# A change to a kernel

A Trainium2 kernel in Tile for eight cores. Each change is traced through the code before it is run; then its result is given, and at the end why.

## The inputs

From the reference program:

~~~python
kernel_name = 'mk_xattn_ffn_d1_seqx_r2_380688'
~~~

The reference program's inputs, by name, type and shape, before any split over the cores:

~~~text
x: bfloat16 [8, 512, 1024]
ctx_512: bfloat16 [8, 512, 256]
L0_ffn_select_weight: bfloat16 [8, 1024, 8]
L0_ffn_select_mean_diff: bfloat16 [8, 1024]
L0_ffn_imp_center: bfloat16 [8]
L0_ffn_imp_slope: bfloat16 [8]
L0_ffn_lora_update: bfloat16 [8, 1024, 8]
L0_ffn_lora_degen: bfloat16 [8, 1024, 8]
L0_ffn_bias_w: bfloat16 [8, 1024]
L0_ffn_debias_w: bfloat16 [8, 1024]
~~~

## The kernel

This version passes the check below.

~~~python
from contextlib import ExitStack
import concourse.bass as bass
from concourse import mybir
from concourse.kernels.custom_comms.operand import get_peer_info
from concourse.libnrt import ArmIdentity
BF = mybir.dt.bfloat16
F32 = mybir.dt.float32
ALU = mybir.AluOpType
ACTF = mybir.ActivationFunctionType
AX = mybir.AxisListType
ET = mybir.EngineType
E = 1024
EPS = 1e-5
SCALE = 1.0 / (32.0 ** 0.5)
CHUNKS = [(0, 1), (128, 1), (256, 1), (384, 1)]
def input_shard_spec():
    s = (("core_a", "core_b", "hbm"), None, None)
    return {"x": s, "ctx_512": s}
def chip(arm):
    base = int(arm) - int(arm) % 8
    by_rank = {a.logical % 8: a.pa for a in (ArmIdentity(base + j, n=512) for j in range(8))}
    return [by_rank[r] for r in range(8)]
def kernel(tc, ins, outs):
    nc = tc.nc
    x, ctx = ins["x"], ins["ctx_512"]
    out = outs[0]
    st = ExitStack()
    const = st.enter_context(tc.sbuf_pool(name="const", bufs=1))
    work = st.enter_context(tc.sbuf_pool(name="work", bufs=3))
    ptp = st.enter_context(tc.sbuf_pool(name="ptp", bufs=8))
    ps_s = st.enter_context(tc.psum_pool(name="ps_s", bufs=3))
    ps_o = st.enter_context(tc.psum_pool(name="ps_o", bufs=1))
    ps_m = st.enter_context(tc.psum_pool(name="ps_m", bufs=1))
    x_sb = [const.tile([128, E], BF, name=f"x_sb{i}") for i in range(4)]
    c_sb = const.tile([128, 4, 256], BF, name="c_sb")
    nc.sync.dma_start(out=x_sb[0][:, 0:512], in_=x[0, 0:128, 0:512])
    nc.scalar.dma_start(out=x_sb[0][:, 512:1024], in_=x[0, 0:128, 512:1024])
    nc.sync.dma_start(out=c_sb[:], in_=ctx[0].rearrange("(p c) e -> p c e", p=128))
    for qc in range(1, 4):
        nc.sync.dma_start(out=x_sb[qc][:], in_=x[0, qc * 128:(qc + 1) * 128, :])
    w_raw = const.tile([128, 8, 4, 16], BF, name="w_raw")
    u_raw = const.tile([128, 8, 4, 16], BF, name="u_raw")
    g_raw = const.tile([128, 8, 4, 16], BF, name="g_raw")
    mdb = const.tile([24, E], BF, name="mdb")
    dgT = const.tile([72, E], BF, name="dgT")
    nc.sync.dma_start(out=mdb[0:8, :], in_=ins["L0_ffn_select_mean_diff"][:, :])
    nc.sync.dma_start(out=mdb[8:16, :], in_=ins["L0_ffn_debias_w"][:, :])
    nc.sync.dma_start(out=mdb[16:24, :], in_=ins["L0_ffn_bias_w"][:, :])
    for t_, nm in ((w_raw, "L0_ffn_select_weight"), (u_raw, "L0_ffn_lora_update"), (g_raw, "L0_ffn_lora_degen")):
        nc.sync.dma_start(out=t_[:].rearrange("p n j r -> p (n j) r"),
                          in_=ins[nm].ap().rearrange("n (j p b) s -> p (n j) (b s)", j=4, b=2))
    cen_b = const.tile([128, 8], BF, name="cen_b")
    slp_b = const.tile([128, 8], BF, name="slp_b")
    nc.sync.dma_start(out=cen_b[:], in_=ins["L0_ffn_imp_center"].ap().rearrange("(o n) -> o n", o=1).broadcast_to([128, 8]))
    nc.sync.dma_start(out=slp_b[:], in_=ins["L0_ffn_imp_slope"].ap().rearrange("(o n) -> o n", o=1).broadcast_to([128, 8]))
    xres = []
    for ci, (t0, s) in enumerate(CHUNKS):
        if s == 1:
            xres.append(x_sb[ci])
            continue
        n, fs = 128 // s, E // s
        xr = const.tile([128, fs], BF, name=f"xr{ci}")
        for i in range(s):
            nc.sync.dma_start(out=xr[i * n:(i + 1) * n, :], in_=x[0, t0:t0 + n, i * fs:(i + 1) * fs])
        xres.append(xr)
    ident = const.tile([128, 128], BF, name="ident")
    nc.gpsimd.memset(ident[:], 1.0)
    nc.gpsimd.affine_select(out=ident[:], in_=ident[:], compare_op=ALU.is_equal, fill=0.0, base=0,
                            pattern=[[-1, 128]], channel_multiplier=1)
    mhalf = const.tile([128, 1], F32, name="mhalf")
    nc.gpsimd.memset(mhalf[:], -0.5)
    zed = const.tile([128, 256], BF, name="zed")
    nc.vector.memset(zed[:], 0.0)
    kT = const.tile([128, 2, 4, 128], BF, name="kT")
    v_sb = const.tile([128, 4, 8, 33], BF, name="v_sb")
    nc.gpsimd.memset(v_sb[:], 1.0)
    qT = [const.tile([128, 8, 128], BF, name=f"qT{i}") for i in range(4)]
    def rstd(ve):
        rs = work.tile([128, 1], F32, tag="rs", name="rs")
        nc.gpsimd.tensor_tensor(out=rs[:], in0=ve[:], in1=mhalf[:], op=ALU.pow)
        return rs
    def prep_q(c):
        stt = work.tile([128, 2, 6], F32, tag="bst", name="bst")
        for hf in range(2):
            nc.vector.bn_stats(out=stt[:, hf, :], in_=x_sb[c][:, hf * 512:(hf + 1) * 512])
            if c and not hf:
                yield
        mv = work.tile([128, 2], F32, tag="mv", name="mv")
        nc.vector.bn_aggr(out=mv[:], in_=stt[:])
        ve = work.tile([128, 1], F32, tag="ve", name="ve")
        nc.vector.tensor_scalar_add(ve[:], mv[:, 1:2], EPS)
        rs = rstd(ve)
        yield
        q = [None, None]
        def norm(half):
            q[half] = work.tile([128, 4, 4, 32], BF, tag=f"q{half}", name="q")
            nc.vector.tensor_scalar(
                out=q[half][:].rearrange("p g v d -> p v g d"),
                in0=x_sb[c][:, half * 512:(half + 1) * 512].rearrange("p (v g d) -> p v g d", v=4, g=4),
                scalar1=mv[:, 0:1], scalar2=rs[:, 0:1], op0=ALU.subtract, op1=ALU.mult)
        def trans(half):
            pq = ps_m.tile([128, 4, 128], BF, tag="m", name="pq")
            for g in range(4):
                nc.tensor.transpose(pq[:, g, :], q[half][:, g].rearrange("p v d -> p (v d)"), ident[:])
            nc.vector.tensor_copy(qT[c][:, half * 4:half * 4 + 4, :], pq[:])
        if c == 0:
            norm(0)
            trans(0)
            norm(1)
            yield
            trans(1)
            yield
            return
        yield
        norm(0)
        norm(1)
        yield
        yield
        trans(0)
        yield
        trans(1)
        yield
    pk = [ps_s.tile([128, 4, 128], BF, tag="s", name=f"pk{i}") for i in range(2)]
    pw = ps_s.tile([128, 256], F32, tag="s", name="pw")
    def warm(k):
        for _ in range(k):
            nc.tensor.matmul(pw[:], lhsT=zed[:, 0:128], rhs=zed[:], start=True, stop=True)
    def prep_k(half):
        for t in range(4):
            nc.tensor.transpose(pk[half][:, t, :], c_sb[:, t, half * 128:(half + 1) * 128], ident[:])
    def copy_k(half, copy):
        copy(kT[:, half], pk[half][:])
    wall = const.tile([128, 8, 8, 17], BF, name="wall")
    crow = const.tile([2, 136], BF, name="crow")
    ones2 = const.tile([2, 128], BF, name="ones2")
    nc.vector.memset(ones2[:], 1.0)
    cen_s = const.tile([128, 8], F32, name="cen_s")
    blk = {}
    def prep_ffn():
        nc.gpsimd.tensor_copy(wall[:, :, :, 0:8].rearrange("p k n s -> p n k s"),
                              w_raw[:].rearrange("p n j (b s) -> p n (j b) s", b=2))
        yield
        pm = ps_m.tile([128, 8, 24], BF, tag="m", name="pm")
        mv_ = mdb[:].rearrange("n (j p b) -> n j b p", j=4, b=2)
        for kb in range(8):
            nc.tensor.transpose(pm[:, kb, :], mv_[:, kb // 2, kb % 2, :], ident[0:24, 0:24])
        mdT = const.tile([128, 8, 24], BF, name="mdT")
        nc.vector.tensor_copy(mdT[:], pm[:])
        yield
        nc.gpsimd.tensor_scalar(out=wall[:, :, :, 8], in0=mdT[:, :, 0:8], scalar1=-2.0, scalar2=None, op0=ALU.mult)
        nc.gpsimd.tensor_copy(wall[:, :, :, 9:17].rearrange("p k n s -> p n k s"),
                              u_raw[:].rearrange("p n j (b s) -> p n (j b) s", b=2))
        msk = const.tile([16, 8, 17], F32, name="msk")
        nc.gpsimd.memset(msk[:], -1.0)
        nc.gpsimd.memset(msk[:, :, 8:9], -0.5)
        yield
        nc.gpsimd.affine_select(out=msk[:, :, 0:9], in_=msk[:, :, 0:9], compare_op=ALU.is_equal, fill=0.0, base=0,
                                pattern=[[-1, 8], [0, 9]], channel_multiplier=1)
        nc.gpsimd.affine_select(out=msk[:, :, 9:17], in_=msk[:, :, 9:17], compare_op=ALU.is_equal, fill=0.0, base=-8,
                                pattern=[[-1, 8], [0, 8]], channel_multiplier=1)
        ones16 = const.tile([16, 2], F32, name="ones16")
        nc.gpsimd.memset(ones16[:], 1.0)
        yield
        gal = const.tile([128, 8, 8, 9], BF, name="gal")
        nc.gpsimd.tensor_copy(gal[:, :, :, 0:8].rearrange("p k n h -> p n k h"),
                              g_raw[:].rearrange("p n j (b h) -> p n (j b) h", b=2))
        nc.gpsimd.tensor_copy(gal[:, :, :, 8], mdT[:, :, 16:24])
        yield
        yield
        pc = ps_m.tile([16, 8, 17], F32, tag="m", name="pc")
        for kb in range(8):
            nc.tensor.matmul(pc[:].rearrange("p n s -> p (n s)"), lhsT=mdT[:, kb, 0:16],
                             rhs=wall[:, kb].rearrange("p n s -> p (n s)"), start=(kb == 0), stop=(kb == 7))
        cm = const.tile([16, 8, 17], F32, name="cm")
        nc.vector.tensor_tensor(out=cm[:], in0=pc[:], in1=msk[:], op=ALU.mult)
        yield
        yield
        pb = ps_m.tile([2, 136], F32, tag="m", name="pb")
        nc.tensor.matmul(pb[:], lhsT=ones16[:], rhs=cm[:].rearrange("p n s -> p (n s)"), start=True, stop=True)
        chi = const.tile([2, 136], BF, name="chi")
        nc.vector.tensor_copy(chi[:], pb[:])
        nc.vector.scalar_tensor_tensor(out=crow[:], in0=chi[:], scalar=selrow[:, 0:1], in1=pb[:],
                                       op0=ALU.mult, op1=ALU.add)
        yield
        for hf in range(2):
            pd = ps_m.tile([72, 4, 128], BF, tag="m", name="pd")
            for kk in range(4):
                nc.tensor.transpose(pd[:, kk, :], gal[:, hf * 4 + kk].rearrange("p n h -> p (n h)"), ident[:])
            nc.vector.tensor_copy(dgT[:, hf * 512:hf * 512 + 512].rearrange("h (j p b) -> h j b p", j=2, b=2),
                                  pd[:].rearrange("h (j b) p -> h j b p", b=2))
            yield
        nc.gpsimd.tensor_tensor(out=cen_s[:], in0=cen_b[:], in1=slp_b[:], op=ALU.mult)
        for s in sorted({s_ for _, s_ in CHUNKS if s_ > 1}):
            n = 128 // s
            b = const.tile([128, 128], F32, name=f"blk{s}")
            nc.gpsimd.memset(b[:], 0.0)
            for dl in range(-(s - 1), s):
                nc.gpsimd.affine_select(out=b[:], in_=b[:], compare_op=ALU.not_equal, fill=1.0 / s, base=dl * n,
                                        pattern=[[-1, 128]], channel_multiplier=1)
                yield
            blk[s] = b
        yield
    prio = const.tile([128, 8], F32, name="prio")
    nc.gpsimd.iota(prio[:], pattern=[[-1, 8]], base=8, channel_multiplier=0, allow_small_or_imprecise_dtypes=True)
    selrow = const.tile([2, 1], F32, name="selrow")
    nc.gpsimd.iota(selrow[:], pattern=[[0, 1]], base=0, channel_multiplier=-1, allow_small_or_imprecise_dtypes=True)
    NCH = len(CHUNKS)
    za = [const.tile([128, 8, 9], F32, name=f"za{ci}") for ci in range(NCH)]
    for ci in range(NCH):
        nc.vector.memset(za[ci][:, :, 8:9], 1.0)
    x2 = [const.tile([128, E // s], F32, name=f"x2_{ci}") for ci, (t0, s) in enumerate(CHUNKS)]
    gat = [const.tile([128, 8, E // s], BF, name=f"gat{ci}") for ci, (t0, s) in enumerate(CHUNKS)]
    bst2 = [const.tile([128, 2 // s, 6], F32, name=f"bst2_{ci}") for ci, (t0, s) in enumerate(CHUNKS)]
    class Round:
        def __init__(self, ci, half, gp, left):
            self.ci, self.half, self.gp, self.left, self.po = ci, half, gp, left, None
    def groups():
        for ci, (t0, s) in enumerate(CHUNKS):
            if s == 1:
                for half in range(2):
                    for gp in range(2):
                        r = Round(ci, half, gp, 2)
                        for gi in range(2):
                            yield ci, r, half, gp * 2 + gi, 1
            else:
                for gp in range(2):
                    r = Round(ci, 0, gp, 2)
                    for half in range(2):
                        yield ci, r, half, gp * 2, 2
    def qk_exp(u):
        ci, r, half, g0, ng = u
        t0, s = CHUNKS[ci]
        n = 128 // s
        qc, off = t0 // 128, t0 % 128
        sc = [ps_s.tile([128, 2, 4, ng, n], F32, tag="s", name="sc") for _ in range(2)]
        for t in range(4):
            for kvl in range(4):
                b = kvl * 32
                nc.tensor.matmul(sc[kvl // 2][:, kvl % 2, t], lhsT=kT[b:b + 32, half, t, :],
                                 rhs=qT[qc][b:b + 32, half * 4 + g0:half * 4 + g0 + ng, off:off + n],
                                 start=True, stop=True, tile_position=(b, 0))
        pts = []
        for i in range(2):
            pt = ptp.tile([128, 2, 4, ng, n], BF, tag="pt", name="pt")
            nc.scalar.activation(out=pt[:].rearrange("p a b c d -> p (a b c d)"),
                                 in_=sc[i][:].rearrange("p a b c d -> p (a b c d)"), func=ACTF.Exp, scale=SCALE)
            pts.append(pt)
        return pts
    def pv(u, pts):
        ci, r, half, g0, ng = u
        t0, s = CHUNKS[ci]
        n = 128 // s
        if r.po is None:
            r.po = ps_o.tile([128, 8, 33], F32, tag="o", name="po")
        part = half if s == 2 else 0
        for kvl in range(4):
            for gi in range(ng):
                slot = kvl * 2 + (g0 + gi) % 2
                for t in range(4):
                    nc.tensor.matmul(r.po[part * n:part * n + n, slot, :], lhsT=pts[kvl // 2][:, kvl % 2, t, gi, :],
                                     rhs=v_sb[:, t, half * 4 + kvl, :], start=(t == 0), stop=(t == 3),
                                     tile_position=(0, part * n))
        r.left -= 1
        if r.left:
            return None
        rc = work.tile([128, 8], F32, tag="rc", name="rc")
        nc.vector.reciprocal(rc[:], r.po[:, :, 32])
        on = work.tile([128, 8, 32], F32, tag="on", name="on")
        nc.vector.tensor_tensor(out=on[:], in0=r.po[:, :, 0:32],
                                in1=rc[:].unsqueeze(2).broadcast_to([128, 8, 32]), op=ALU.mult)
        def fv(ap):
            hb = r.half * 512
            return ap[:, hb:hb + 512].rearrange("p (k g d) -> p k g d", k=4, g=2)[:, :, r.gp, :]
        eng = nc.vector if ci == len(CHUNKS) - 1 else nc.gpsimd
        eng.tensor_tensor(out=fv(x2[ci]), in0=fv(xres[ci]), in1=on[:].rearrange("p (k g) d -> p k (g d)", g=2),
                          op=ALU.add)
        if r.gp == 0:
            return None
        def stats():
            nc.vector.bn_stats(out=bst2[ci][:, r.half, :], in_=x2[ci][:, r.half * 512:r.half * 512 + 512])
        return stats
    tail = [False]
    lock = [None]
    def pst(shape, dt, name):
        if tail[0]:
            return ps_s.tile(shape, dt, tag="s", name=name)
        return ps_m.tile(shape, dt, tag="m", name=name)
    def ffn(ci, cc):
        t0, s = CHUNKS[ci]
        n, fs, nb = 128 // s, E // s, 8 // s
        mv = work.tile([128, 2], F32, tag="mv2", name="mv2")
        nc.vector.bn_aggr(out=mv[:], in_=bst2[ci][:])
        ve = work.tile([128, 1], F32, tag="ve2", name="ve2")
        if s == 1:
            mean = mv[:, 0:1]
            nc.vector.tensor_scalar_add(ve[:], mv[:, 1:2], EPS)
        else:
            nc.vector.scalar_tensor_tensor(out=mv[:, 1:2], in0=mv[:, 0:1], scalar=mv[:, 0:1], in1=mv[:, 1:2],
                                           op0=ALU.mult, op1=ALU.add)
            yield
            pmv = pst([128, 2], F32, "pmv")
            nc.tensor.matmul(pmv[:], lhsT=blk[s][:], rhs=mv[:], start=True, stop=True)
            mvc = work.tile([128, 2], F32, tag="mvc", name="mvc")
            nc.vector.tensor_copy(mvc[:], pmv[:])
            mean = mvc[:, 0:1]
            nc.vector.scalar_tensor_tensor(out=ve[:], in0=mvc[:, 0:1], scalar=mvc[:, 0:1], in1=mvc[:, 1:2],
                                           op0=ALU.mult, op1=ALU.subtract)
            nc.vector.tensor_scalar(out=ve[:], in0=ve[:], scalar1=-1.0, scalar2=EPS, op0=ALU.mult, op1=ALU.add)
        rs = rstd(ve)
        hh = work.tile([128, 1], F32, tag="hh", name="hh")
        nc.vector.reciprocal(hh[:], ve[:])
        nc.vector.tensor_scalar(out=hh[:], in0=hh[:], scalar1=-E * EPS, scalar2=float(E), op0=ALU.mult, op1=ALU.add)
        yield
        yield
        h = work.tile([128, fs], BF, tag="h", name="h")
        nc.vector.tensor_scalar(out=h[:], in0=x2[ci][:], scalar1=mean, scalar2=rs[:, 0:1],
                                op0=ALU.subtract, op1=ALU.mult)
        yield
        yield
        hv = h[:].rearrange("t (j p b) -> t j b p", p=128, b=2)
        hT = work.tile([128, nb, 128], BF, tag="hT", name="hT")
        for l0 in range(0, nb, 4):
            ph = pst([128, 4, 128], BF, "ph")
            for lb in range(l0, l0 + 4):
                nc.tensor.transpose(ph[:, lb - l0, :], hv[:, lb // 2, lb % 2, :], ident[:])
            nc.vector.tensor_copy(hT[:, l0:l0 + 4], ph[:])
            yield
        pr = pst([128, 8, 17], F32, "pr")
        lock[0] = ci
        for i in range(s):
            nc.tensor.matmul(pr[i * n:i * n + n].rearrange("p n s -> p (n s)"), lhsT=ones2[:, 0:n], rhs=crow[:],
                             start=True, stop=False, tile_position=(0, i * n))
        for kb in range(8):
            src, lb = kb // nb, kb % nb
            for i in range(s):
                nc.tensor.matmul(pr[i * n:i * n + n].rearrange("p n s -> p (n s)"),
                                 lhsT=hT[:, lb, src * n:src * n + n],
                                 rhs=wall[:, kb].rearrange("p n s -> p (n s)"), start=False, stop=(kb == 7),
                                 tile_position=(0, i * n))
            if kb == 3 and not tail[0]:
                yield
        df = work.tile([128, 8, 8], F32, tag="df", name="df")
        nc.vector.tensor_copy(df[:], pr[:, :, 0:8])
        den = work.tile([128, 8], F32, tag="den", name="den")
        nc.vector.tensor_scalar_add(den[:], pr[:, :, 8], hh[:, 0:1])
        nc.vector.tensor_copy(za[ci][:, :, 0:8], pr[:, :, 9:17])
        lock[0] = None
        yield
        nc.vector.tensor_tensor(out=df[:], in0=df[:], in1=df[:], op=ALU.mult)
        nc.vector.reciprocal(den[:], den[:])
        num = work.tile([128, 8], F32, tag="num", name="num")
        nc.vector.tensor_reduce(out=num[:], in_=df[:], axis=AX.X, op=ALU.add)
        nc.vector.tensor_tensor(out=den[:], in0=den[:], in1=slp_b[:], op=ALU.mult)
        nc.vector.tensor_tensor(out=num[:], in0=num[:], in1=den[:], op=ALU.mult)
        nc.vector.tensor_tensor(out=num[:], in0=num[:], in1=cen_s[:], op=ALU.subtract)
        yield
        yield
        ez = work.tile([128, 8], F32, tag="ez", name="ez")
        nc.scalar.activation(out=ez[:], in_=num[:], func=ACTF.Exp, scale=-1.0)
        yield
        yield
        dd = work.tile([128, 8], F32, tag="dd", name="dd")
        nc.vector.tensor_scalar_add(dd[:], ez[:], 1.0)
        dm = work.tile([128, 1], F32, tag="dm", name="dm")
        nc.vector.tensor_reduce(out=dm[:], in_=dd[:], axis=AX.X, op=ALU.min)
        oh = work.tile([128, 8], F32, tag="oh", name="oh")
        nc.vector.scalar_tensor_tensor(out=oh[:], in0=dd[:], scalar=dm[:, 0:1], in1=prio[:],
                                       op0=ALU.is_equal, op1=ALU.mult)
        gm = work.tile([128, 1], F32, tag="gm", name="gm")
        nc.vector.reciprocal(gm[:], dm[:])
        cm = work.tile([128, 1], F32, tag="cm", name="cm")
        nc.vector.tensor_reduce(out=cm[:], in_=oh[:], axis=AX.X, op=ALU.max)
        om = work.tile([128, 1], F32, tag="om", name="om")
        nc.gpsimd.tensor_scalar(out=om[:], in0=gm[:], scalar1=-1.0, scalar2=1.0, op0=ALU.mult, op1=ALU.add)
        dg = work.tile([128, 128], BF, tag="dg", name="dg")
        nc.gpsimd.tensor_scalar(out=dg[:], in0=ident[:], scalar1=om[:, 0:1], scalar2=None, op0=ALU.mult)
        nc.vector.tensor_scalar(out=oh[:], in0=oh[:], scalar1=cm[:, 0:1], scalar2=gm[:, 0:1],
                                op0=ALU.is_equal, op1=ALU.mult)
        z = work.tile([128, 72], BF, tag="z", name="z")
        nc.vector.tensor_tensor(out=z[:].rearrange("p (n s) -> p n s", s=9), in0=za[ci][:],
                                in1=oh[:].unsqueeze(2).broadcast_to([128, 8, 9]), op=ALU.mult)
        yield
        yield
        pz = pst([72, n], BF, "pz")
        nc.tensor.transpose(pz[:], z[0:n, :], ident[0:n, 0:n])
        zT = work.tile([72, n], BF, tag="zT", name="zT")
        nc.vector.tensor_copy(zT[:], pz[:])
        yield
        y = gat[ci]
        for c0 in range(0, fs, 512):
            w = min(512, fs)
            pf = pst([128, w], F32, "pf")
            for i in range(s):
                nc.tensor.matmul(pf[i * n:i * n + n, :], lhsT=zT[:], rhs=dgT[:, i * fs + c0:i * fs + c0 + w],
                                 start=True, stop=False, tile_position=(0, i * n))
            nc.tensor.matmul(pf[:], lhsT=dg[:], rhs=h[:, c0:c0 + w], start=False, stop=True)
            nc.vector.tensor_tensor(out=y[:, 0, c0:c0 + w], in0=pf[:], in1=x2[ci][:, c0:c0 + w], op=ALU.add)
            yield
        for arm in tc.SwitchCoreId([ET.Pool], n=256):
            rank = arm.logical % 8
            pas = chip(arm)
            if rank == 0:
                cc.wait_entry_barrier(synchronizes=[y[:, 1:8, :]])
                cc.wait_inc(cc.sems[ci], sum(get_peer_info(pas[r], pas[0]).peer_dma_mask.bit_count()
                                             for r in range(1, 8)), acquire=[y[:, 1:8, :]])
            else:
                p = get_peer_info(arm.pa, pas[0])
                cc.remote_dma(y[:, rank, :], y[:, 0, :], remote_sem=cc.sems[ci], pid=p.peer_pid,
                              routing_id=p.peer_routing_id, dma_engine_mask=p.peer_dma_mask)
        for arm in tc.SwitchCoreId([ET.SP], n=256):
            if arm.logical % 8 == 0:
                for i in range(s):
                    nc.sync.dma_start(out=out[:, t0:t0 + n, i * fs:(i + 1) * fs].rearrange("r t f -> t r f"),
                                      in_=y[i * n:i * n + n, :, :])
        yield
    with tc.collective(replica_groups=[list(range(8))], shared_outs=[g[:, 1:8, :] for g in gat], sems=NCH) as cc:
        lanes = {"w": [], "q": []}
        def step(key):
            if lock[0] is not None and lock[0] != key:
                return
            while lanes.get(key):
                try:
                    next(lanes[key][0])
                    return
                except StopIteration:
                    lanes[key].pop(0)
            lanes.pop(key, None)
        man = tc.manual_schedule(engines={ET.PE, ET.Activation, ET.DVE, ET.Pool})
        man.__enter__()
        pq0 = prep_q(0)
        next(pq0)
        warm(9)
        prep_k(0)
        copy_k(0, nc.scalar.copy)
        nc.gpsimd.tensor_copy(v_sb[:, :, :, 0:32], c_sb[:].rearrange("p c (k d) -> p c k d", d=32))
        prep_k(1)
        copy_k(1, nc.scalar.copy)
        next(pq0)
        lanes["w"] += [prep_ffn()]
        lanes["q"] += [pq0, prep_q(1)]
        us = list(groups())
        D = 2
        pts = []
        last = {}
        for k, u in enumerate(us):
            last[u[0]] = k
        todo = []
        for k in range(len(us) + D):
            if k < len(us):
                pts.append(qk_exp(us[k]))
            else:
                tail[0] = True
            if k in (9, 17):
                lanes["q"] = [prep_q(2 if k == 9 else 3)]
            f = pv(us[k - D], pts[k - D]) if k >= D else None
            for rr in range(2):
                for key in list(lanes):
                    if key != "q" or rr == 0:
                        step(key)
                if rr == 0:
                    for g_ in todo:
                        g_()
                    todo = [f] if f else []
            if k >= D:
                ci = us[k - D][0]
                if last[ci] == k - D:
                    for g_ in todo:
                        g_()
                    todo = []
                    lanes[ci] = [ffn(ci, cc)]
            if k == len(us) - 1:
                man.__exit__(None, None, None)
        while lanes:
            for key in list(lanes):
                step(key)
    st.close()
~~~

## The check

Each version is built for the chip and then run in the instruction-level simulator with its race detector on. The run must end, and the outputs must be finite and agree with the reference within bounds. A version can fail by a data race, a semaphore race, a deadlock, NaN or inf, wrong values, a read of memory that it has not written, or a refusal by the build. The simulator fills memory that was never written with NaN and refuses most reads of bytes that still belong to an earlier tile. Tile gives a tile its slot at its first write; tiles of one tag take their slots in the order in which the code first writes them, while other ready work may be reordered; a deadlock over slots is found when the kernel is built.

## Change 1, to the kernel above

~~~diff
--- before.py
+++ after.py
@@ -12,6 +12,7 @@
 E = 1024
 EPS = 1e-5
 SCALE = 1.0 / (32.0 ** 0.5)
+KMAX2 = (75.0 / (32.0 * SCALE)) ** 2
 CHUNKS = [(0, 1), (128, 1), (256, 1), (384, 1)]
 def input_shard_spec():
     s = (("core_a", "core_b", "hbm"), None, None)
@@ -34,8 +35,8 @@
     x_sb = [const.tile([128, E], BF, name=f"x_sb{i}") for i in range(4)]
     c_sb = const.tile([128, 4, 256], BF, name="c_sb")
     nc.sync.dma_start(out=x_sb[0][:, 0:512], in_=x[0, 0:128, 0:512])
-    nc.scalar.dma_start(out=x_sb[0][:, 512:1024], in_=x[0, 0:128, 512:1024])
-    nc.sync.dma_start(out=c_sb[:], in_=ctx[0].rearrange("(p c) e -> p c e", p=128))
+    nc.scalar.dma_start(out=c_sb[:], in_=ctx[0].rearrange("(p c) e -> p c e", p=128))
+    nc.sync.dma_start(out=x_sb[0][:, 512:1024], in_=x[0, 0:128, 512:1024])
     for qc in range(1, 4):
         nc.sync.dma_start(out=x_sb[qc][:], in_=x[0, qc * 128:(qc + 1) * 128, :])
     w_raw = const.tile([128, 8, 4, 16], BF, name="w_raw")
@@ -130,6 +131,76 @@
             nc.tensor.transpose(pk[half][:, t, :], c_sb[:, t, half * 128:(half + 1) * 128], ident[:])
     def copy_k(half, copy):
         copy(kT[:, half], pk[half][:])
+    blk4 = const.tile([128, 4], BF, name="blk4")
+    nc.gpsimd.memset(blk4[:], 1.0)
+    nc.gpsimd.affine_select(out=blk4[:], in_=blk4[:], compare_op=ALU.is_ge, fill=0.0, base=0,
+                            pattern=[[-32, 4]], channel_multiplier=1)
+    nc.gpsimd.affine_select(out=blk4[:], in_=blk4[:], compare_op=ALU.is_ge, fill=0.0, base=31,
+                            pattern=[[32, 4]], channel_multiplier=-1)
+    ksq = [const.tile([128, 4, 128], BF, name=f"ksq{i}") for i in range(2)]
+    unsafe = const.tile([1, 1], mybir.dt.int32, name="unsafe")
+    def k_norms():
+        nrm = ps_s.tile([128, 2, 4, 4], F32, tag="s", name="nrm")
+        for half in range(2):
+            for t in range(4):
+                nc.tensor.matmul(nrm[:, half, t, :], lhsT=ksq[half][:, t, :], rhs=blk4[:], start=True, stop=True)
+        m1 = work.tile([128, 1], BF, tag="m1", name="m1")
+        nc.vector.tensor_reduce(out=m1[:], in_=nrm[:].rearrange("p a b c -> p (a b c)"), axis=AX.X, op=ALU.max)
+        pm1 = ps_s.tile([1, 128], BF, tag="s", name="pm1")
+        nc.tensor.transpose(pm1[:], m1[:], ident[:])
+        m2 = work.tile([1, 1], F32, tag="m2", name="m2")
+        nc.vector.tensor_reduce(out=m2[:], in_=pm1[:], axis=AX.X, op=ALU.max)
+        nc.vector.tensor_scalar(out=unsafe[:], in0=m2[:], scalar1=KMAX2, scalar2=None, op0=ALU.is_gt)
+    def exact_attention():
+        for c in range(4):
+            stt = work.tile([128, 2, 6], F32, tag="bst", name="bst")
+            for hf in range(2):
+                nc.vector.bn_stats(out=stt[:, hf, :], in_=x_sb[c][:, hf * 512:(hf + 1) * 512])
+            mv = work.tile([128, 2], F32, tag="mv", name="mv")
+            nc.vector.bn_aggr(out=mv[:], in_=stt[:])
+            ve = work.tile([128, 1], F32, tag="ve", name="ve")
+            nc.vector.tensor_scalar_add(ve[:], mv[:, 1:2], EPS)
+            rs = rstd(ve)
+            for half in range(2):
+                q = work.tile([128, 4, 4, 32], BF, tag=f"q{half}", name="q")
+                nc.vector.tensor_scalar(
+                    out=q[:].rearrange("p g v d -> p v g d"),
+                    in0=x_sb[c][:, half * 512:(half + 1) * 512].rearrange("p (v g d) -> p v g d", v=4, g=4),
+                    scalar1=mv[:, 0:1], scalar2=rs[:, 0:1], op0=ALU.subtract, op1=ALU.mult)
+                pq = ps_m.tile([128, 4, 128], BF, tag="m", name="pq")
+                for g in range(4):
+                    nc.tensor.transpose(pq[:, g, :], q[:, g].rearrange("p v d -> p (v d)"), ident[:])
+                qx = work.tile([128, 4, 128], BF, tag="qx", name="qx")
+                nc.vector.tensor_copy(qx[:], pq[:])
+                for g in range(4):
+                    for kvl in range(4):
+                        b, kv = kvl * 32, half * 4 + kvl
+                        sx = ps_s.tile([128, 512], F32, tag="s", name="sx")
+                        nc.tensor.matmul(sx[:], lhsT=qx[b:b + 32, g, :],
+                                         rhs=kT[b:b + 32, half].rearrange("p c k -> p (c k)"),
+                                         start=True, stop=True, tile_position=(b, 0))
+                        nm = work.tile([128, 1], F32, tag="nm", name="nm")
+                        nc.vector.tensor_reduce(out=nm[:], in_=sx[:], axis=AX.X, op=ALU.max)
+                        nc.vector.tensor_scalar(out=nm[:], in0=nm[:], scalar1=-SCALE, scalar2=None, op0=ALU.mult)
+                        px = work.tile([128, 4, 128], BF, tag="px", name="px")
+                        nc.scalar.activation(out=px[:].rearrange("p c k -> p (c k)"), in_=sx[:], func=ACTF.Exp,
+                                             scale=SCALE, bias=nm[:, 0:1])
+                        pp = ps_m.tile([128, 4, 128], BF, tag="m", name="pp")
+                        for t in range(4):
+                            nc.tensor.transpose(pp[:, t, :], px[:, t, :], ident[:])
+                        pxT = work.tile([128, 4, 128], BF, tag="pxT", name="pxT")
+                        nc.vector.tensor_copy(pxT[:], pp[:])
+                        ox = ps_o.tile([128, 33], F32, tag="o", name="ox")
+                        for t in range(4):
+                            nc.tensor.matmul(ox[:], lhsT=pxT[:, t, :], rhs=v_sb[:, t, kv, :],
+                                             start=(t == 0), stop=(t == 3))
+                        rx = work.tile([128, 1], F32, tag="rx", name="rx")
+                        nc.vector.reciprocal(rx[:], ox[:, 32:33])
+                        xc = x_sb[c][:, kv * 128 + g * 32:kv * 128 + g * 32 + 32]
+                        nc.vector.scalar_tensor_tensor(out=xc, in0=ox[:, 0:32], scalar=rx[:, 0:1], in1=xc,
+                                                       op0=ALU.mult, op1=ALU.add)
+        nc.vector.memset(kT[:], 0.0)
+        nc.vector.memset(v_sb[:, :, :, 0:32], 0.0)
     wall = const.tile([128, 8, 8, 17], BF, name="wall")
     crow = const.tile([2, 136], BF, name="crow")
     ones2 = const.tile([2, 128], BF, name="ones2")
@@ -209,7 +280,8 @@
     for ci in range(NCH):
         nc.vector.memset(za[ci][:, :, 8:9], 1.0)
     x2 = [const.tile([128, E // s], F32, name=f"x2_{ci}") for ci, (t0, s) in enumerate(CHUNKS)]
-    gat = [const.tile([128, 8, E // s], BF, name=f"gat{ci}") for ci, (t0, s) in enumerate(CHUNKS)]
+    PIECES = [[(0, E)]] * (NCH - 1) + [[(c0, 256) for c0 in range(0, E, 256)]]
+    gat = [[const.tile([128, 8, w], BF, name=f"gat{ci}_{c0}") for c0, w in PIECES[ci]] for ci in range(NCH)]
     bst2 = [const.tile([128, 2 // s, 6], F32, name=f"bst2_{ci}") for ci, (t0, s) in enumerate(CHUNKS)]
     class Round:
         def __init__(self, ci, half, gp, left):
@@ -386,34 +458,34 @@
         zT = work.tile([72, n], BF, tag="zT", name="zT")
         nc.vector.tensor_copy(zT[:], pz[:])
         yield
-        y = gat[ci]
-        for c0 in range(0, fs, 512):
-            w = min(512, fs)
-            pf = pst([128, w], F32, "pf")
-            for i in range(s):
-                nc.tensor.matmul(pf[i * n:i * n + n, :], lhsT=zT[:], rhs=dgT[:, i * fs + c0:i * fs + c0 + w],
-                                 start=True, stop=False, tile_position=(0, i * n))
-            nc.tensor.matmul(pf[:], lhsT=dg[:], rhs=h[:, c0:c0 + w], start=False, stop=True)
-            nc.vector.tensor_tensor(out=y[:, 0, c0:c0 + w], in0=pf[:], in1=x2[ci][:, c0:c0 + w], op=ALU.add)
-            yield
-        for arm in tc.SwitchCoreId([ET.Pool], n=256):
-            rank = arm.logical % 8
-            pas = chip(arm)
-            if rank == 0:
-                cc.wait_entry_barrier(synchronizes=[y[:, 1:8, :]])
-                cc.wait_inc(cc.sems[ci], sum(get_peer_info(pas[r], pas[0]).peer_dma_mask.bit_count()
-                                             for r in range(1, 8)), acquire=[y[:, 1:8, :]])
-            else:
-                p = get_peer_info(arm.pa, pas[0])
-                cc.remote_dma(y[:, rank, :], y[:, 0, :], remote_sem=cc.sems[ci], pid=p.peer_pid,
-                              routing_id=p.peer_routing_id, dma_engine_mask=p.peer_dma_mask)
-        for arm in tc.SwitchCoreId([ET.SP], n=256):
-            if arm.logical % 8 == 0:
-                for i in range(s):
-                    nc.sync.dma_start(out=out[:, t0:t0 + n, i * fs:(i + 1) * fs].rearrange("r t f -> t r f"),
-                                      in_=y[i * n:i * n + n, :, :])
-        yield
-    with tc.collective(replica_groups=[list(range(8))], shared_outs=[g[:, 1:8, :] for g in gat], sems=NCH) as cc:
+        for pi, (c0, w) in enumerate(PIECES[ci]):
+            y = gat[ci][pi]
+            for c1 in range(0, w, 512):
+                w1 = min(w, 512)
+                pf = pst([128, w1], F32, "pf")
+                nc.tensor.matmul(pf[:], lhsT=zT[:], rhs=dgT[:, c0 + c1:c0 + c1 + w1], start=True, stop=False)
+                nc.tensor.matmul(pf[:], lhsT=dg[:], rhs=h[:, c0 + c1:c0 + c1 + w1], start=False, stop=True)
+                nc.vector.tensor_tensor(out=y[:, 0, c1:c1 + w1], in0=pf[:], in1=x2[ci][:, c0 + c1:c0 + c1 + w1],
+                                        op=ALU.add)
+                yield
+            sem = cc.sems[ci + pi]
+            for arm in tc.SwitchCoreId([ET.Pool], n=256):
+                rank = arm.logical % 8
+                pas = chip(arm)
+                if rank == 0:
+                    cc.wait_entry_barrier(synchronizes=[y[:, 1:8, :]])
+                    cc.wait_inc(sem, sum(get_peer_info(pas[r], pas[0]).peer_dma_mask.bit_count()
+                                         for r in range(1, 8)), acquire=[y[:, 1:8, :]])
+                else:
+                    p = get_peer_info(arm.pa, pas[0])
+                    cc.remote_dma(y[:, rank, :], y[:, 0, :], remote_sem=sem, pid=p.peer_pid,
+                                  routing_id=p.peer_routing_id, dma_engine_mask=p.peer_dma_mask)
+            for arm in tc.SwitchCoreId([ET.SP], n=256):
+                if arm.logical % 8 == 0:
+                    nc.sync.dma_start(out=out[:, t0:t0 + n, c0:c0 + w].rearrange("r t f -> t r f"), in_=y[:])
+        yield
+    with tc.collective(replica_groups=[list(range(8))], shared_outs=[g[:, 1:8, :] for gs in gat for g in gs],
+                       sems=sum(len(p) for p in PIECES)) as cc:
         lanes = {"w": [], "q": []}
         def step(key):
             if lock[0] is not None and lock[0] != key:
@@ -434,8 +506,14 @@
         copy_k(0, nc.scalar.copy)
         nc.gpsimd.tensor_copy(v_sb[:, :, :, 0:32], c_sb[:].rearrange("p c (k d) -> p c k d", d=32))
         prep_k(1)
+        for hf in range(2):
+            nc.scalar.activation(out=ksq[hf][:], in_=pk[hf][:], func=ACTF.Square)
         copy_k(1, nc.scalar.copy)
         next(pq0)
+        k_norms()
+        flag = nc.values_load(unsafe[0:1, 0:1], engines={ET.PE, ET.Activation, ET.DVE, ET.Pool}, min_val=0, max_val=1)
+        with tc.If(flag > 0, preferred_fallthrough_block=False):
+            exact_attention()
         lanes["w"] += [prep_ffn()]
         lanes["q"] += [pq0, prep_q(1)]
         us = list(groups())
@@ -452,15 +530,15 @@
                 tail[0] = True
             if k in (9, 17):
                 lanes["q"] = [prep_q(2 if k == 9 else 3)]
+            for key in list(lanes):
+                if key != "q":
+                    step(key)
             f = pv(us[k - D], pts[k - D]) if k >= D else None
-            for rr in range(2):
-                for key in list(lanes):
-                    if key != "q" or rr == 0:
-                        step(key)
-                if rr == 0:
-                    for g_ in todo:
-                        g_()
-                    todo = [f] if f else []
+            for g_ in todo:
+                g_()
+            todo = [f] if f else []
+            for key in list(lanes):
+                step(key)
             if k >= D:
                 ci = us[k - D][0]
                 if last[ci] == k - D:
~~~

### Trace

**Step 1, the hunks.**
1. `KMAX2` is a new constant.
2. `c_sb` moves to the scalar queue, and the second half of `x_sb[0]` moves to sync.
3. `blk4`, `ksq`, `unsafe`, `k_norms` and `exact_attention` are new. They use PSUM tags "s", "m" and "o", and work tags old (bst, mv, ve, rs, q0, q1) and new (m1, m2, qx, nm, px, pxT, rx).
4. `PIECES` and a nested `gat` split chunk 3 into four tiles of 256 columns.
5. The end of `ffn` loops over pieces, with semaphore `cc.sems[ci + pi]`.
6. `shared_outs` is flattened, and `sems` becomes the sum of pieces.
7. Two `Square` activations, `k_norms()`, `values_load` and `tc.If` enter the prologue.
8. The lane steps move: non-q lanes are stepped before `pv`, and all lanes after it.

**Step 2, constant and loads.** SCALE is 0.17678, so 32·SCALE is 5.657, 75/5.657 is 13.26, and KMAX2 is about 175.8. Both moved DMAs write the same bytes as before, and their readers `bn_stats`, `prep_k` and the `v_sb` copy depend on them through the tiles. DMAs from different queues are not ordered, but they write disjoint tiles or halves, so no order is needed.

**Step 3, `blk4`.** The first select keeps p − 32j ≥ 0 and the second keeps 31 + 32j − p ≥ 0. Column 0 holds ones on partitions 0–31 and column 3 on 96–127. `memset` writes all bytes first. Everything is in SBUF, which GpSimd may touch.

**Step 4, slots of tag "s" in the prologue.** There are three slots. `warm(9)` writes `pw`, then `prep_k(0)` writes `pk[0]`, then `prep_k(1)` writes `pk[1]`. Can `nrm` get a slot? `pw` has no accessor after the warm matmuls, so its slot is free. `pm1` comes next and can take one of the `pk` slots: `pk[0]` is last read by its `Square` and `pk[1]` by `copy_k(1, ...)`, both earlier in code than `k_norms()`. There is no cycle.

**Step 5, operands of `k_norms`.** `ksq[half][:, t, :]` is [128,128] bf16 and `blk4` is [128,4], so the output is [128,4] fp32 at one of eight disjoint column sets. Each is a single matmul with `start=True`; the clearing of bits by a later start leaves earlier data intact, since the Trainium skill's PSUM page says only bits are cleared. `ksq` is written by `Square` for both halves before this. The maximum is written to bf16 `m1`, which is a selection and not a sum. Whether the builder objects to a bf16 maximum is not in printed lines. The transpose of `m1` [128,1] gives [1,128] bf16, matching `pm1`, with an even unit-step count. `m2` is fp32, and `unsafe` is int32 0 or 1, within `max_val=1`. Each DVE instruction has at most one PSUM input.

**Step 6, the branch.** For ordinary inputs a 32-wide key has squared norm near 32, below 175.8, so the flag should be 0. If the branch is taken: `x_sb[c]` gains the attention result, then `kT` and `v_sb[..., 0:32]` become zero. Later scores are 0, weights are 1, the ones column sums to 512, and the numerator is 0, so `x2` is the updated x. That is the right value. `qT[0]` half 0 was already formed, but zero `kT` makes it irrelevant.

**Step 7, slots in the branch.** `next(pq0)` twice has run `norm(0)`, `trans(0)` and `norm(1)`, so `q[1]` of tag q1 stays live until `trans(1)` after the branch. The branch takes four tiles of q1 with three slots. Can the third one wait on the live tile? Slots are described as coming from a free pool, so the two others alternate: each is free once its four transposes are done. PSUM "m" and "o" have one slot each; `pq` is copied before `pp`, `pp` is copied before the next `pp`, and `ox` is consumed within its trip. Inside the branch only PE, ACT, DVE and Pool work, the four engines that load the flag. How the builder joins the two paths' semaphores is not printed.

**Step 8, operands in the branch.** `sx` is 512 fp32, one bank. `qx[b:b+32]` and `kT[b:b+32]` start at the same partition, matching `tile_position=(b, 0)`. Successive row tiles write different "s" slots, whose size is set by `sc` at 4 KiB; two of them never share a bank while live. The banks used in all are 3·2 + 1 + 1 = 8, as before.

**Step 9, SBUF.** The split of `gat` keeps 64 KiB. Additions are 2 KiB for `ksq`, 9 KiB for qx, px and pxT, and small tiles. A rough sum is near 170 KiB, below about 208.

**Step 10, pieces and semaphores.** Chunks 0, 1 and 2 use semaphores 0, 1 and 2; chunk 3 uses 3, 4, 5 and 6. The total is 3·1 + 4 = 7, so every index exists and none is shared. Chunk 0: w = 1024, w1 = 512, c1 = 0 and 512. Chunk 3: w1 = 256, c1 = 0, with c0 = 0, 256, 512, 768. `y[:, 0, c1:c1 + w1]` stays inside its tile. Each piece has its own barrier, `wait_inc` and `acquire` on `y[:, 1:8, :]` before the SP store of `y[:]`. The store shape [128,8,w] matches the rearranged `out`. Rank 0's Pool waits on piece 0 before piece 1, and peers send piece 0 first, needing nothing from rank 0 beyond the barrier. No cycle appears.

**Step 11, the moved steps and the lock.** Does `q` still finish in time? k=0 runs `trans(1)` of chunk 0; prep_q(1) steps at k=1 to 7, with `trans(0)` at 6 and `trans(1)` at 7. Chunk 1 begins at k=8.

prep_q(2) starts at k=9. `ffn(0)` is added at the end of k=9 and takes two steps a trip: 1,2 at k=10; 3,4 at 11; 5,6 at 12. Step 7 runs at k=13 before `pv` and sets `lock[0] = 0` across its yield. In the second pass "q" precedes key 0, so `step("q")` returns with nothing done: one q step is lost, which the old order avoided.

The remaining q steps are k=14 (bare yield), k=15 `trans(0)`, k=16 `trans(1)`. Is that too late? `qk_exp` at k=16 is half 0 and reads `half * 4 + g0`, that is rows 0–3 written at k=15. Half 1 is first read at k=20.

**Step 12, the same for chunk 3.** At k=17 the old list is replaced; prep_q(2) had nothing left after `trans(1)`. prep_q(3): 17, 18, 19, 20 (`norm`), 21 lost to `ffn(1)` step 7, 22, 23 `trans(0)`, 24 `trans(1)`. `qk_exp` at k=24 reads half 0, and half 1 comes at k=28. This holds with no trip to spare.

**Step 13, the rest of the lanes.** prep_ffn ends about k=6, so `crow`, `dgT` and `cen_s` exist before k=13. While `pr` holds the one "m" slot, the lock keeps other lanes off; `pv` and `qk_exp` use "o" and "s". `ffn(2)` takes its locked step at k=29, before `tail` at k=32. `todo` still runs after `pv` and is flushed before `ffn` is added, so `bst2` is complete.

**Step 14, weighing.** No certain fault was found. The riskiest new access is the read of `qT[2]` at k=16 after the lost step; the half-0 index `half * 4 + g0` closes it, with `trans(0)` at k=15. Residual risk lies in the builder: a branch inside the manual schedule with the live q1 tile, and the bf16 maximum. The forecast is a pass.

Verdict before the run: it passes the check (chance of passing: 75 in 100).

### Result

The version deadlocked.

~~~text
concourse.bass_interp.DeadlockException: Deadlock detected!
Tile q_640 (needed by I-269, BassTileConditionalBlock from kernel.py::515) is waiting for a slot of tag 'q1' of pool 'work' (bufs=3); only 1 of that tag's slots is held (by q_238), but this control-flow block can't start until as many are free as its body uses.
If the tiles on a line above must be live at the same time, raise bufs= for their tag or give some of them another tag.
Core 0, ins I-3198, InstMatmult from kernel.py::311 deadlocked waiting for instruction I-3194, InstMemset from kernel.py::202 to complete in instruction I-3198
Core 0, ins I-3198, InstMatmult from kernel.py::311 deadlocked waiting for instruction I-3173, InstMatmult from kernel.py::179 to start in instruction I-3198
Core 0, ins I-3198, InstMatmult from kernel.py::311 deadlocked waiting for instruction I-269, BassTileConditionalBlock from kernel.py::515 to start in instruction I-3198
Core 0, ins I-3199, InstMatmult from kernel.py::311 deadlocked waiting for instruction I-3194, InstMemset from kernel.py::202 to complete in instruction I-3199
Core 0, ins I-3199, InstMatmult from kernel.py::311 deadlocked waiting for instruction I-3198, InstMatmult from kernel.py::311 to start in instruction I-3199
Core 0, ins I-3199, InstMatmult from kernel.py::311 deadlocked waiting for instruction I-3173, InstMatmult from kernel.py::179 to start in instruction I-3199
Core 0, ins I-3200, InstMatmult from kernel.py::311 deadlocked waiting for instruction I-3198, InstMatmult from kernel.py::311 to start in instruction I-3200
Core 0, ins I-3201, InstMatmult from kernel.py::311 deadlocked waiting for instruction I-3194, InstMemset from
~~~

## Trying a fix

The message says that block I-269, the `tc.If`, needs slots of tag 'q1' (bufs=3) for its body, while `q_238` holds one. Before the block, `next(pq0)` has run twice: `norm(0)`, `trans(0)`, `norm(1)`. `trans(1)`, the last reader of the `norm(1)` tile, comes after the branch, at k=0. `exact_attention` writes four tiles of `tag=f"q{half}"` for half 1, so it uses all three slots, and the block starts only when all three are free. The block waits for `trans(1)`, which stands behind it. Step 7 let two free slots alternate; a block reserves its whole need first. One repair is to keep the live tile out of the tags used in the body. Renaming there leaves the prologue order alone. The other shared tags, bst, mv, ve, rs, q0, "s", "m" and "o", have no tile live across the block. The message is cut after I-3201.

~~~diff
--- before.py
+++ after.py
@@ -163,5 +163,5 @@
             rs = rstd(ve)
             for half in range(2):
-                q = work.tile([128, 4, 4, 32], BF, tag=f"q{half}", name="q")
+                q = work.tile([128, 4, 4, 32], BF, tag=f"xq{half}", name="xq")
                 nc.vector.tensor_scalar(
                     out=q[:].rearrange("p g v d -> p v g d"),
~~~

The body no longer asks for q1, so the live tile of `norm(1)` can wait for `trans(1)` behind the block. The tags xq0 and xq1 add two times three slots of 1 KiB, 6 KiB per partition, which leaves the total well under about 208 KiB. No other tag of the `work` or PSUM pools has a tile live across the branch. What remains is a fault that the deadlock hid, in the branch's joins, the seven semaphores or the moved lane steps. Chance of passing: 85 in 100.

The patched version passed the check.

The run confirms that the deadlock over `q1` is gone; the patched version was not run on a chip. The patch cures the fault, since the body shares neither q tag with the live tile. It gives up 6 KiB per partition, of which the 3 KiB for `xq0` were not needed. A third `next(pq0)` before the `tc.If` would be another place to mend. The result does not show whether the branch was taken.

## Why change 1 failed

Tile schedules an `If` as one discrete unit, and by the message it starts only when as many slots are free as its body uses; code that is ordered behind it, as `trans(1)` is in this manual schedule, cannot free them. Before the change no block stood between `norm(1)` and `trans(1)`, and later tiles of the tag took their slots one at a time, so two free slots were enough.

On a chip. The build stops while the instructions are being ordered, so no program exists and nothing reaches a chip.

The trace in hindsight. Step 7 went wrong. It found the right tile and asked the right question: "Can the third one wait on the live tile?" It closed it with "Slots are described as coming from a free pool, so the two others alternate". That treats the branch body as ordinary code taking slots tile by tile. What was not checked is what the block needs before it may start.

Step 14 kept "the live q1 tile" as residual risk but ranked the read of `qT[2]` higher. The recount of steps 11 and 12 holds: `trans(0)` falls at k = 15 and k = 23, ahead of the reads at k = 16 and k = 24.

Step 10 has a false sentence that did not matter here: "Rank 0's Pool waits on piece 0 before piece 1". As called here, `cc.wait_inc` only declares the count and holds no engine; rank 0's later reads and writes of the `acquire=` buffer, such as the SP store of `y[:]`, wait for it.

To carry over. When a Tile `If` is inserted between a tile's write and its last read, check each tag the body shares with that tile: the slots the body takes for its own new tiles must be free before the block starts, without help from code that is ordered after the block.
